# A change to a kernel

A Trainium2 kernel in raw Bass. Each change is traced through the code before it is run; then its result is given, and at the end why.

## The inputs

From the reference program:

~~~python
kernel_name = 'mk_decoder_postln_d1_seqx_r8_0f99c6'
~~~

The reference program's inputs, by name, type and shape:

~~~text
x: float32 [64, 64, 128]
ctx_1024: float32 [64, 64, 128]
L0_attn_W_dtw: float32 [64, 128]
L0_attn_W_dt: float32 [128, 64]
L0_attn_b_dt: float32 [128]
L0_attn_A_log: float32 [128, 16]
L0_attn_W_B: float32 [16, 128]
L0_attn_W_C: float32 [16, 128]
L0_attn_Dp: float32 [128]
L0_attn_ln_g: float32 [128]
L0_attn_ln_b: float32 [128]
L0_attn_W_out: float32 [128, 128]
L0_xattn_igate_kernel: float32 [384, 4]
L0_xattn_igate_bias: float32 [4]
L0_xattn_fgate_kernel: float32 [384, 4]
L0_xattn_fgate_bias: float32 [4]
L0_xattn_outnorm_scale: float32 [128]
L0_ffn_gate_w: float32 [128, 8]
L0_ffn_w1: float32 [8, 128, 512]
L0_ffn_w3: float32 [8, 128, 512]
L0_ffn_w2: float32 [8, 512, 128]
~~~

## The kernel

This version passes the check below. Parts that the changes do not touch are left out, as marked.

~~~python
import concourse.bass as bass
from concourse import mybir
from contextlib import ExitStack
def decoder_layer(nc, x_tok, x_T, ctx_tok, ctx_T, W_dtw, W_dt_T, b_dt, A_log, W_BC_T, Dp, ln_g, ln_b, W_out_T,
                  gate_kernel, gate_bias, outnorm, router_w, w1, w3, w2, out):
    f32, bf16, i32 = mybir.dt.float32, mybir.dt.bfloat16, mybir.dt.int32
    ALU, ACT, AX = mybir.AluOpType, mybir.ActivationFunctionType, mybir.AxisListType
    ds = bass.ds
# ... lines 9 to 15 stand in the diff
    TB = CH // P
    H = 4
    NT = T // P
    BIG = 1.0e30
    NR, RS = 22, 13
    ctx = ExitStack()
    with ctx:
        def sb(name, shape, dt=f32):
            return ctx.enter_context(nc.sbuf_tensor(name, shape, dt))
        def pb(name, shape):
# ... lines 26 to 43 stand in the diff
        wout = sb("wout", [D, D])
        gk = sb("gk", [P, 3, 2 * H])
# ... lines 46 to 54 stand in the diff
        gwc = sb("gwc", [D, D])
# ... lines 56 to 58 left out
        eps5 = sb("eps5", [P, 1])
# ... lines 60 to 67 stand in the diff
        h = sb("h", [P, 3, 2 * CH])
        hc = sb("hc", [P, 4, 2 * CH])
        y_sb = sb("y_sb", [D, CH])
        ysq = sb("ysq", [D, CH])
# ... lines 72 to 79 left out
        mv2 = sb("mv2", [P, TB, 2])
# ... lines 81 to 86 stand in the diff
        gates = sb("gates", [P, NCH, TB, 2 * H])
        NG = NT * H
# ... lines 89 to 98 left out
        floor_ = sb("floor_", [P, NG])
# ... lines 100 to 108 stand in the diff
        hsum = sb("hsum", [P, TB * H])
# ... lines 110 to 118 stand in the diff
        REG = T + P
        NTIL = K2 * T // P + E
        NTAB = NTIL + 1
        SPARE = NTAB - K2 * T // P
# ... lines 123 to 129 stand in the diff
        w1_sb = w1_flat[:].rearrange("p (e f) -> p e f", e=E)
        w3_sb = w3_flat[:].rearrange("p (e f) -> p e f", e=E)
# ... lines 132 to 149 left out
        destf = sb("destf", [P, K2, TB])
# ... lines 151 to 157 stand in the diff
        skip = sb("skip", [P, E])
# ... lines 159 to 177 left out
        x2_all = xT
        w2_flat = x1T_all[:, 0:E * F]
        xg_dram = nc.dram_tensor("xg_dram", (E * REG + SPARE * P, ROW), f32, kind="Internal").ap()
# ... lines 181 to 186 stand in the diff
        pC = pb("pC", [P, 2, CH])
        py = pb("py", [P, CH])
        pq = pb("pq", [P, CH])
        x_first = sem("x_first")
        x_rest = sem("x_rest")
        step_weights = sem("step_weights")
# ... lines 193 to 196 left out
        router_loaded = sem("router_loaded")
# ... lines 198 to 207 stand in the diff
        proj_made = sem("proj_made")
# ... lines 209 to 211 left out
        dl_made = sem("dl_made")
        abs_done = sem("abs_done")
        relu_done = sem("relu_done")
        exp_done = sem("exp_done")
        log_done = sem("log_done")
# ... lines 217 to 233 stand in the diff
        var_made = sem("var_made")
# ... lines 235 to 239 left out
        z_stats_done = sem("z_stats_done")
# ... lines 241 to 246 stand in the diff
        x1T_copied = sem("x1T_copied")
        g_done = sem("g_done")
        g_copied = sem("g_copied")
# ... lines 250 to 255 left out
        x1c_loaded = sem("x1c_loaded")
# ... lines 257 to 267 left out
        n_step = sem("n_step")
        hv_done = sem("hv_done")
        cen_done = sem("cen_done")
        sq_done = sem("sq_done")
        vsum_done = sem("vsum_done")
# ... lines 273 to 281 left out
        x2T_copied = sem("x2T_copied")
# ... lines 283 to 310 left out
        last_scaled = sem("last_scaled")
# ... lines 312 to 317 stand in the diff
        LW = 7
        ONE = 1
        primed = (hT_cp, log_decay_done, C_done, hv_done, ranks_read, x2_kept, share_exp_done, D_done, x2T_done, rows_done)
        def tokens(c):
            return slice(c * CH, (c + 1) * CH)
# ... lines 323 to 332 left out
        def _(sp):
# ... lines 334 to 344 left out
            for dst, src in ((dp[:], Dp), (lng[:], ln_g), (lnb[:], ln_b), (wout[:], W_out_T),
                             (gk[:], gate_kernel.rearrange("(s p) g -> p s g", p=P)),
                             (gbias[:], gate_bias.broadcast_to([P, 2 * H]))):
                sp.dma_start(dst, src).then_inc(weights_loaded, 16)
            sp.dma_start(xbuf[:], x_blocks[:, 0]).then_inc(tokens_loaded, 16)
# ... lines 350 to 366 stand in the diff
            m_v = m_dram.rearrange("(c n) (j s) -> j c n s", n=TB * H, j=2)
# ... lines 368 to 381 left out
            def load_v(c, again=True):
# ... lines 383 to 385 left out
                for b in range(TB):
                    sp.dma_start(V1[:, H * b:H * b + H, 0:S // 2],
                                 c_blocks[:, ds(c, 1), b].rearrange("p c (h e) -> p (c h) e", h=H)).then_inc(values_loaded, 16)
            def load_x1(c, again=True):
# ... lines 390 to 396 stand in the diff
                sp.dma_start(x2_all[:, ds(c * CH, CH)].rearrange("p (b d) -> p b d", b=TB),
# ... lines 398 to 450 left out
            for c in range(NCH):
                sp.dma_start(y0_all[:, c * CH:(c + 1) * CH].rearrange(v4, b=TB), y_blocks[0][:, c]).then_inc(y_in[c], 16)
            for c in range(NCH):
                sp.wait_ge(last_scaled, c + 1)
                sp.dma_start(out_blocks[:, c], y1_all[:, c * CH:(c + 1) * CH].rearrange(v4, b=TB)).then_inc(stored, 16)
# ... lines 456 to 486 stand in the diff
            def residual(c):
                pool.wait_ge(tokens_loaded, 16 * (c + 1))
                if c:
                    pool.wait_ge(z_done, c)
# ... lines 491 to 517 stand in the diff
            nc.gpsimd.memset(V1[:, :, S // 2:], 1.0).then_inc(g_const, 1)
# ... lines 519 to 534 left out
            nc.gpsimd.iota(zrow[:, :, D].bitcast(i32), pattern=[[P, E + SPARE]], base=K2 * T,
                           channel_multiplier=1).then_inc(g_const, 1)
            nc.gpsimd.affine_select(out=tri_s[:], in_=tri_s[:], compare_op=ALU.is_gt, fill=0.0, base=0,
                                    pattern=[[1, P]], channel_multiplier=-1).then_inc(g_const, 1)
# ... lines 539 to 590 left out
            for c in range(NCH):
                pool.wait_ge(y_in[c], 32)
                tok = slice(c * CH, (c + 1) * CH)
                nc.gpsimd.tensor_tensor(x2_all[:, tok], x2_all[:, tok], y1_all[:, tok], ALU.add).then_inc(last_residual_done, 1)
        @block.tensor
        def _(pe):
            pe.wait_ge(step_weights, 80)
# ... lines 598 to 655 stand in the diff
            def variance(c):
# ... lines 657 to 687 left out
# ... lines 688 to 740 stand in the diff
            pe.wait_ge(gate_step, 3)
            nc.tensor.transpose(pC[:, 0, 0:P], g_sb[:], ident[:]).then_inc(gate_step, 1)
            pe.wait_ge(gate_step, 5)
            nc.tensor.transpose(pC[:, 1, 0:P], mrow[:], ident[:]).then_inc(gate_step, 1)
            pe.wait_ge(floor_ready, 1)
            HD = D // H
            def scores(c, heads):
# ... lines 748 to 750 left out
                for hh in heads:
                    bank = (pa if hh < 2 else pB)[:, hh % 2]
                    rows = slice(HD * hh, HD * hh + HD)
# ... lines 754 to 820 left out
            with pe.Fori(0, NCH - 2) as c:
# ... lines 822 to 828 stand in the diff
                i = 4 * q + slot
                eo = pe.value_load(eoff[0:1, ds(i, 1)], **tiles)
# ... lines 831 to 883 left out
        def _(act):
# ... lines 885 to 890 left out
            def fold(c):
# ... lines 892 to 894 left out
                nc.scalar.activation(plog[:], pq[:], ACT.Abs, bias=bdt[:]).then_inc(abs_done, 1)
                nc.scalar.activation(prel[:], pq[:], ACT.Relu, bias=bdt[:]).then_inc(relu_done, 1)
            def soften(c):
                act.wait_ge(abs_done, c + 1)
# ... lines 899 to 924 stand in the diff
            def square_y(c):
# ... lines 926 to 928 left out
                nc.scalar.activation(ysq[:], pq[:], ACT.Square).then_inc(ysq_done, 1)
# ... lines 930 to 936 left out
            def z_scale(c):
                act.wait_ge(z_mean_done, c + 1)
                if c:
                    act.wait_ge(shift_done, c)
                nc.scalar.activation(lv2[:], mv2[:, :, 1], ACT.Ln, bias=eps5[:]).then_inc(z_log_done, 1)
                act.wait_ge(z_log_done, c + 1)
                nc.scalar.activation(rstd2[:], lv2[:], ACT.Exp, scale=-0.5).then_inc(z_rstd_done, 1)
            def normal_x1(c):
# ... lines 945 to 949 left out
                last.then_inc(x1_done, 1)
            def copy_x1T(c):
                act.wait_ge(x1T_done, c + 1)
# ... lines 953 to 991 stand in the diff
            nc.scalar.activation(gabs[:].rearrange(v3, h=H), fg, ACT.Abs).then_inc(gate_act_step, 1)
            act.wait_ge(gate_act_step, 1)
            nc.scalar.activation(gexp[:], gabs[:], ACT.Exp, scale=-1.0).then_inc(gate_act_step, 1)
# ... lines 995 to 997 left out
            nc.scalar.activation(floor_[:], nlog[:], ACT.Exp, scale=-1.0).then_inc(floor_ready, 1)
# ... lines 999 to 1012 stand in the diff
                    nc.scalar.activation(vrs[:], vlog[:], ACT.Exp, scale=-0.5).then_inc(vrs_done, 1)
                if back:
                    rows, _ = row_buffers(c - 1)
# ... lines 1016 to 1071 left out
            def scale_rows(c):
                act.wait_ge(last_shift_done, c + 1)
                act.wait_ge(last_residual_done, c + 1)
                for b in range(TB):
                    rows = slice((c * TB + b) * D, (c * TB + b + 1) * D)
                    last = nc.scalar.activation(y1_all[:, rows], y0_all[:, rows], ACT.Identity,
                                                scale=last_rs[c % 2][:, b:b + 1], bias=last_nm[:, c % 2, b:b + 1])
                last.then_inc(last_scaled, 1)
            for c in range(NCH):
# ... lines 1081 to 1085 left out
                nc.scalar.activation(last_rs[c % 2][:], last_lv[c % 2][:], ACT.Exp, scale=-0.5).then_inc(last_rstd_done, 1)
                if c:
                    scale_rows(c - 1)
# ... lines 1089 to 1105 stand in the diff
            nc.vector.tensor_scalar(gw[:], wout[:], lng[:], None, ALU.mult)
            nc.vector.tensor_copy(lnb_rep[:], lnb[:].to_broadcast([D, P]))
            nc.vector.tensor_scalar(diag_dp[:], ident[:], dp[:], None, ALU.mult)
            dve.wait_ge(ident_ready, 3)
            nc.vector.tensor_tensor(gkv[:], gk[:, 1], gk[:, 2], ALU.add).then_inc(proj_inputs, 1)
            dve.wait_ge(proj_made, 1)
            nc.vector.tensor_copy(gwc[:], pq[:, 0:D])
# ... lines 1113 to 1124 stand in the diff
                dve.wait_ge(u_done, K + 1)
                if K >= 3:
                    dve.wait_ge(hc_done, K - 2)
                nc.vector.tensor_tensor_scan(h[:, K % 3], bank[:].rearrange("p a t -> p (a t)"), u[:, K % 3], 0.0, ALU.mult,
                                             ALU.add).then_inc(h_done, 1)
# ... lines 1130 to 1144 left out
            def row_means(c):
                dve.wait_ge(z_stats_done, c + 1)
                if c:
                    dve.wait_ge(shift_done, c)
# ... lines 1149 to 1159 stand in the diff
                                        gbias[:].unsqueeze(1).to_broadcast([P, TB, 2 * H]), ALU.add).then_inc(g_copied, 1)
            product(0)
            for c in range(NCH + 3):
                for k in range(STEPS):
# ... lines 1164 to 1170 left out
                    if 2 <= c <= NCH + 1:
                        if k == 0:
# ... lines 1173 to 1180 stand in the diff
            gv = gates[:].rearrange("p c b g -> p (c b) g")
            dve.wait_ge(g_copied, NCH)
# ... lines 1183 to 1197 left out
            HD = D // H
            M = TB * H
            NSTEP = 8
            two = lambda v: v.rearrange("p (a m) -> p a m", a=2)
            pav = pC[:, :, 0:(M // 2) * (HD + 1)].rearrange("p a (m e) -> p a m e", e=HD + 1)
# ... lines 1203 to 1209 left out
            def weights(c, pair):
# ... lines 1211 to 1213 left out
                for hh in (2 * pair, 2 * pair + 1):
                    bank = (pa if hh < 2 else pB)[:, hh % 2, 0:TB * S].rearrange("p (b s) -> p b s", s=S)
# ... lines 1216 to 1218 left out
            def normalize(c, part):
# ... lines 1220 to 1229 left out
                if part == 2:
                    dve.wait_ge(n_step, s0 + 2)
                    nc.vector.tensor_scalar(norm[:], norm[:], 1e-6, None, ALU.add).then_inc(n_step, 1)
                if part == 3:
                    dve.wait_ge(n_step, s0 + 3)
# ... lines 1235 to 1266 stand in the diff
                    for b in range(TB):
                        last = nc.vector.bn_stats(st[:, b], z[:, b])
                    last.then_inc(n_step, 1)
# ... lines 1270 to 1415 left out
            def tlink(ins):
                steps[0] += 1
                ins.then_inc(t_step, 1)
                dve.wait_ge(t_step, steps[0])
            dve.wait_ge(idx_done, NCH)
# ... lines 1421 to 1428 stand in the diff
            tlink(nc.vector.tensor_tensor(tge, tix[:].unsqueeze(2).to_broadcast(tshape),
                                          cum[:].unsqueeze(1).to_broadcast(tshape), ALU.is_ge))
# ... lines 1431 to 1492 left out
_LAYOUT = [
    ("x_tok", lambda i: i["x"].reshape(4096, 128)),
    ("x_T", lambda i: i["x"].reshape(4096, 128).T),
    ("ctx_tok", lambda i: i["ctx_1024"].reshape(4096, 128)),
    ("ctx_T", lambda i: i["ctx_1024"].reshape(4096, 128).T),
# ... lines 1498 to 1504 stand in the diff
    ("ln_b", lambda i: i["L0_attn_ln_b"][:, None]),
    ("W_out_T", lambda i: i["L0_attn_W_out"].T),
# ... lines 1507 to 1534 left out
~~~

## The check

Each version is built for the chip and then run in the instruction-level simulator with its race detector on. The run must end, and the outputs must be finite and agree with the reference within bounds. A version can fail by a data race, a semaphore race, a deadlock, NaN or inf, wrong values, a read of memory that it has not written, or a refusal by the build. The simulator fills memory that was never written with NaN and refuses most reads of bytes that still belong to an earlier tile. The race detector takes semaphore waits and drains, with what follows from them, as order. Queue order serves between TensorE's matmuls and transposes, except in the row-tile case below; on another engine it does not order a compute instruction's write after an earlier compute instruction's read, whatever the distance. It also counts as data races, when nothing orders them, two engines on one PSUM bank and 32-partition quadrant, reads included; two matmuls from different row tiles of one tiling mode into one bank and quadrant; and two Pool instructions in which different Q7 cores both read or both write the same 16 partitions, the cores being counted from each operand's start partition. A wait on an engine's compute instruction covers its earlier compute instructions. Most reads of SBUF or PSUM bytes last written under another tensor's name are refused, padding included.

## Change 1, to the kernel above

~~~diff
--- before.py
+++ after.py
@@ -9,7 +9,7 @@
     P = 128
     D, T = x_T.shape
     S = 64
-    N = W_BC_T.shape[1] // 2
+    N = A_log.shape[1]
     R = W_dtw.shape[0]
     CH = 512
     NCH = T // CH
@@ -26,18 +26,15 @@
             return ctx.enter_context(nc.psum_tensor(name, shape, f32))
         def sem(name):
             return ctx.enter_context(nc.semaphore(name))
-        G = D * N // P
-        DG = P // N
-        SG = 32 // DG
-        STEPS = G // 2
+        STEPS = N // 2
+        N2 = 2 * N
         wdtw = sb("wdtw", [R, D])
         wdt = sb("wdt", [R, D])
         mdt = sb("mdt", [D, D])
         bdt = sb("bdt", [D, 1])
-        alog = sb("alog", [P, G])
-        Aneg = sb("Aneg", [P, G])
+        alog = sb("alog", [D, N])
+        Aneg = sb("Aneg", [D, N])
         wbc = sb("wbc", [D, 2 * N])
-        wrep = sb("wrep", [D, 2, P])
         dp = sb("dp", [D, 1])
         lng = sb("lng", [D, 1])
         lnb = sb("lnb", [D, 1])
@@ -46,9 +43,8 @@
         gkv = sb("gkv", [P, 2 * H])
         gbias = sb("gbias", [P, 2 * H])
         ident = sb("ident", [P, P])
-        ident32 = sb("ident32", [P, 32])
-        sel4 = sb("sel4", [P, 4 * P])
-        ysel = sb("ysel", [P, SG, 32])
+        part_id = sb("part_id", [96, N2], bf16)
+        sel = sb("sel", [96, N, P], bf16)
         center = sb("center", [P, P])
         onesd = sb("onesd", [D, 1])
         gw = sb("gw", [D, D])
@@ -60,8 +56,11 @@
         xT = sb("xT", [D, T])
         delta = sb("delta", [D, 2, CH])
         dx = sb("dx", [D, 2, CH])
-        Brep = sb("Brep", [P, 2, CH])
-        Crep = sb("Crep", [P, 2, CH])
+        bc_raw = sb("bc_raw", [N2, CH])
+        bc_rest = sb("bc_rest", [N2, CH])
+        bc_mid = sb("bc_mid", [N2, CH], bf16)
+        bcs = sb("bcs", [96, 2, CH], bf16)
+        Crep = sb("Crep", [P, 4, 2, CH])
         prel = sb("prel", [D, CH])
         plog = sb("plog", [D, CH])
         u = sb("u", [P, 3, 2 * CH])
@@ -81,6 +80,8 @@
         lv2 = sb("lv2", [P, TB])
         rstd2 = sb("rstd2", [P, TB])
         nm2 = sb("nm2", [P, TB])
+        minus = sb("minus", [P, TB])
+        mm2 = sb("mm2", [P, TB])
         cT_st = sb("cT_st", [D, CH])
         x1_all = sb("x1_all", [P, NCH, TB, D])
         x1T_all = sb("x1T_all", [D, T])
@@ -100,9 +101,9 @@
         maskT = sb("maskT", [P, S])
         onorm = sb("onorm", [P, D])
         x2_st = y_sb[:].rearrange("p (b d) -> p b d", b=TB)
-        x1c = sb("x1c", [P, TB, D])
+        x1c = Crep[:, 1, 1].rearrange("p (b d) -> p b d", b=TB)
         x1Tc, cTc = dx[:, 0], dx[:, 1]
-        V1 = sb("V1", [P, TB * H, S // 2 + 1])
+        V1 = hc[:, 1, 0:TB * H * (S // 2 + 1)].rearrange("p (m e) -> p m e", m=TB * H)
         lmask, Dm, Cm, mb = u[:, 0], h[:, 0], h[:, 1], hc[:, 0]
         norm = sb("norm", [P, TB * H])
         norm_inv = sb("norm_inv", [P, TB * H])
@@ -110,9 +111,9 @@
         vsum = sb("vsum", [P, TB * H])
         vlog = sb("vlog", [P, TB * H])
         vrs = sb("vrs", [P, TB * H])
-        hv = sb("hv", [P, TB * H, S // 2])
-        cen = sb("cen", [P, TB * H, S // 2])
-        sq = sb("sq", [P, TB * H, S // 2])
+        hv = Crep[:, 0, 0].rearrange("p (m e) -> p m e", m=TB * H)
+        cen = Crep[:, 0, 1].rearrange("p (m e) -> p m e", m=TB * H)
+        sq = Crep[:, 1, 0].rearrange("p (m e) -> p m e", m=TB * H)
         E, F = w1.shape[0], w1.shape[2]
         FB = F // P
         K2 = 2
@@ -123,7 +124,7 @@
         ROW = D + 2
         x2r = sb("x2r", [P, K2, TB, ROW])
         x2r_last = sb("x2r_last", [P, K2, TB, ROW])
-        x2T_st = sb("x2T_st", [D, CH])
+        x2T_st = Crep[:, 2, 0]
         rw = sb("rw", [D, E])
         w1_flat = sb("w1_flat", [D, E * F])
         w3_flat = sb("w3_flat", [D, E * F])
@@ -151,7 +152,7 @@
         regbase = sb("regbase", [P, E])
         cnt = sb("cnt", [P, E])
         kstep = sb("kstep", [P, E, T // P])
-        kcmp = sb("kcmp", [P, E, T // P])
+        kcmp = ysq[:, 0:E * T // P].rearrange("p (e t) -> p e t", e=E)
         ntl = sb("ntl", [P, E])
         cum = sb("cum", [P, E])
         onesf = sb("onesf", [P, E])
@@ -181,6 +182,7 @@
         y2_dram = nc.dram_tensor("y2_dram", (K2 * T + (E + SPARE) * P, D), f32, kind="Internal").ap()
         y_blocks = y2_dram[0:K2 * T].rearrange("(k c b p) d -> k p c b d", k=K2, p=P, b=TB)
         v4 = "p (b d) -> p b d"
+        c_dram = nc.dram_tensor("c_dram", (NCH, N, CH), f32, kind="Internal").ap()
         m_dram = nc.dram_tensor("m_dram", (NG, P), f32, kind="Internal").ap()
         pa = pb("pa", [P, 2, CH])
         pB = pb("pB", [P, 2, CH])
@@ -198,10 +200,9 @@
         ffn_loaded = sem("ffn_loaded")
         zeros_ready = sem("zeros_ready")
         ident_ready = sem("ident_ready")
-        ysel_ready = sem("ysel_ready")
-        ident32_ready = sem("ident32_ready")
+        part_id_ready = sem("part_id_ready")
+        onesd_ready = sem("onesd_ready")
         sel_ready = sem("sel_ready")
-        wrep_ready = sem("wrep_ready")
         mdt_made = sem("mdt_made")
         mdt_copied = sem("mdt_copied")
         proj_inputs = sem("proj_inputs")
@@ -217,17 +218,19 @@
         delta_done = sem("delta_done")
         dx_done = sem("dx_done")
         delta_marked = sem("delta_marked")
-        B_made = sem("B_made")
-        B_copied = sem("B_copied")
-        C_made = sem("C_made")
-        C_copied = sem("C_copied")
-        dx_spread = sem("dx_spread")
-        delta_spread = sem("delta_spread")
+        BC_made = sem("BC_made")
+        BC_kept = sem("BC_kept")
+        BC_hi_done = sem("BC_hi_done")
+        BC_rest_done = sem("BC_rest_done")
+        BC_mid_done = sem("BC_mid_done")
+        BC_lo_done = sem("BC_lo_done")
+        C_stored = sem("C_stored")
+        B_spread = sem("B_spread")
         a_ready = sem("a_ready")
         u_done = sem("u_done")
         h_done = sem("h_done")
         hc_done = sem("hc_done")
-        quad_summed = sem("quad_summed")
+        y_summed = sem("y_summed")
         y_copied = sem("y_copied")
         yc_made = sem("yc_made")
         ysq_done = sem("ysq_done")
@@ -241,6 +244,7 @@
         z_mean_done = sem("z_mean_done")
         z_log_done = sem("z_log_done")
         z_rstd_done = sem("z_rstd_done")
+        minus_done = sem("minus_done")
         shift_done = sem("shift_done")
         x1_done = sem("x1_done")
         x1T_done = sem("x1T_done")
@@ -312,6 +316,7 @@
         stored = sem("stored")
         x_in, m_in, y_out = ([sem(f"{name}{r}") for r in range(4)] for name in ("x_in", "m_in", "y_out"))
         y_in = [sem(f"y_in{c}") for c in range(NCH)]
+        C_in = [sem(f"C_in{r}") for r in range(4)]
         passed = sem("passed")
         x_blocks = x_tok.rearrange("(c b p) d -> p c b d", p=P, b=TB)
         out_blocks = out.rearrange("(c b p) d -> p c b d", p=P, b=TB)
@@ -350,17 +355,32 @@
             sp.dma_start(cT_st[:], ctx_T[:, 0:CH]).then_inc(context_loaded, 16)
             sp.dma_start(onorm[:], outnorm.broadcast_to([P, D])).then_inc(onorm_loaded, 16)
             sp.dma_start(rw[:], router_w).then_inc(router_loaded, 16)
-            for c in range(1, NCH + 1):
+            def store_C(c):
+                sp.wait_ge(BC_kept, c + 1)
+                sp.dma_start(c_dram[c], bc_raw[N:N2]).then_inc(C_stored, 16)
+            def load_C(K):
+                c, k = K // STEPS, K % STEPS
+                sp.wait_ge(C_stored, 16 * (c + 1))
+                if K >= 4:
+                    sp.wait_ge(hc_done, K - 3)
+                sp.dma_start(Crep[:, K % 4], c_dram[c:c + 1, 2 * k:2 * k + 2].broadcast_to([P, 2, CH])).then_inc(C_in[K % 4], 16)
+            def next_rows(c):
                 if c < NCH:
                     sp.wait_ge(residual_done, c)
                     sp.dma_start(xbuf[:], x_blocks[:, c]).then_inc(tokens_loaded, 16)
                 if c >= 2:
                     sp.wait_ge(g_done, c - 1)
                     sp.dma_start(cT_st[:], ctx_T[:, tokens(c - 1)]).then_inc(context_loaded, 16)
-                if c == 1:
-                    sp.dma_start(w1_sb, w1.rearrange("e d f -> d e f")).then_inc(ffn_loaded, 16)
-                if c == 2:
-                    sp.dma_start(w3_sb, w3.rearrange("e d f -> d e f")).then_inc(ffn_loaded, 16)
+            store_C(0)
+            for c in range(NCH):
+                for k in range(STEPS):
+                    load_C(STEPS * c + k)
+                    if k == 4 and c + 1 < NCH:
+                        store_C(c + 1)
+                    if k == 3 and c >= 2:
+                        next_rows(c - 1)
+            for c in (NCH - 1, NCH):
+                next_rows(c)
             sp.wait_ge(m_ready, 1)
             sp.dma_start(m_dram, mrow[:]).then_inc(m_stored, 16)
             sp.wait_ge(m_stored, 16)
@@ -390,7 +410,7 @@
                 if again:
                     sp.wait_ge(z2_done, c)
                     close_wait(sp)
-                sp.dma_start(x1c[:], x1_all[:, ds(c, 1)].rearrange("p c b d -> p (c b) d")).then_inc(x1c_loaded, 16)
+                sp.dma_start(x1c, x1_all[:, ds(c, 1)].rearrange("p c b d -> p (c b) d")).then_inc(x1c_loaded, 16)
             def keep_x2(c):
                 sp.wait_ge(x2_done, c + 1)
                 close_wait(sp)
@@ -456,31 +476,43 @@
             sp.wait_ge(stored, 16 * NCH)
         @block.gpsimd
         def _(pool):
+            nc.gpsimd.memset(part_id[:], 0.0).then_inc(zeros_ready, 1)
             nc.gpsimd.memset(ident[:], 0.0).then_inc(zeros_ready, 1)
-            nc.gpsimd.memset(ysel[:], 1.0).then_inc(zeros_ready, 1)
             nc.gpsimd.memset(eps5[:], 1e-5).then_inc(ident_ready, 1)
             pool.wait_ge(zeros_ready, 2)
+            for part in range(3):
+                if part:
+                    pool.wait_ge(part_id_ready, part)
+                v = part_id[N2 * part:N2 * (part + 1)]
+                nc.gpsimd.affine_select(out=v, in_=v, compare_op=ALU.not_equal, fill=1.0, base=0,
+                                        pattern=[[-1, N2]], channel_multiplier=1).then_inc(part_id_ready, 1)
+            pool.wait_ge(part_id_ready, 3)
             nc.gpsimd.affine_select(out=ident[:], in_=ident[:], compare_op=ALU.not_equal, fill=1.0, base=0,
                                     pattern=[[-1, P]], channel_multiplier=1).then_inc(ident_ready, 1)
-            nc.gpsimd.affine_select(out=ysel[:], in_=ysel[:], compare_op=ALU.is_ge, fill=0.0, base=0,
-                                    pattern=[[DG * N, SG], [-N, 32]], channel_multiplier=1).then_inc(ysel_ready, 1)
-            pool.wait_ge(ysel_ready, 1)
-            nc.gpsimd.affine_select(out=ysel[:], in_=ysel[:], compare_op=ALU.is_ge, fill=0.0, base=N - 1,
-                                    pattern=[[-DG * N, SG], [N, 32]], channel_multiplier=-1).then_inc(ysel_ready, 1)
-            nc.gpsimd.memset(onesd[:], 1.0 / D).then_inc(ysel_ready, 1)
+            nc.gpsimd.memset(onesd[:], 1.0 / D).then_inc(onesd_ready, 1)
+            nc.gpsimd.memset(minus[:], -1.0).then_inc(onesd_ready, 1)
             pool.wait_ge(ident_ready, 2)
             nc.gpsimd.tensor_scalar(center[:], ident[:], -1.0 / D, None, ALU.add).then_inc(ident_ready, 1)
+            pool.wait_ge(onesd_ready, 2)
+            def split_rest(c):
+                pool.wait_ge(BC_hi_done, c + 1)
+                if c:
+                    pool.wait_ge(BC_lo_done, c)
+                nc.gpsimd.tensor_tensor(bc_rest[:], bc_raw[:], bcs[0:N2, c % 2], ALU.subtract).then_inc(BC_rest_done, 1)
+            def split_lo(c):
+                pool.wait_ge(BC_mid_done, c + 1)
+                nc.gpsimd.tensor_tensor(bcs[2 * N2:3 * N2, c % 2], bc_rest[:], bc_mid[:], ALU.subtract).then_inc(BC_lo_done, 1)
             def add_delta(c):
                 pool.wait_ge(log_done, c + 1)
                 pool.wait_ge(relu_done, c + 1)
                 if c >= 2:
-                    pool.wait_ge(delta_spread, STEPS * (c - 1))
+                    pool.wait_ge(a_ready, STEPS * (c - 1))
                 nc.gpsimd.tensor_tensor(delta[:, c % 2], prel[:], plog[:], ALU.add).then_inc(delta_done, 1)
             def make_dx(c):
                 pool.wait_ge(delta_done, c + 1)
                 pool.wait_ge(x_rest if c else x_first, 16)
                 if c >= 2:
-                    pool.wait_ge(dx_spread, STEPS * (c - 1))
+                    pool.wait_ge(u_done, STEPS * (c - 1))
                 nc.gpsimd.tensor_tensor(dx[:, c % 2], delta[:, c % 2], xT[:, tokens(c)], ALU.mult).then_inc(dx_done, 1)
                 pool.wait_ge(dx_done, c + 1)
                 nc.gpsimd.memset(delta[:, c % 2, 0:CH:S], BIG).then_inc(delta_marked, 1)
@@ -491,27 +523,41 @@
                 pool.wait_ge(proj_copied, 1)
                 nc.gpsimd.tensor_tensor(xc[:], xbuf[:], cvec[:].unsqueeze(1).to_broadcast([P, TB, D]),
                                         ALU.add).then_inc(residual_done, 1)
+            def row_shift(c):
+                pool.wait_ge(z_rstd_done, c + 1)
+                nc.gpsimd.tensor_tensor(mm2[:], mv2[:, :, 0], minus[:], ALU.mult).then_inc(minus_done, 1)
+                pool.wait_ge(minus_done, c + 1)
+                if c:
+                    pool.wait_ge(x1_done, c)
+                nc.gpsimd.tensor_tensor(nm2[:], mm2[:], rstd2[:], ALU.mult).then_inc(shift_done, 1)
             def weigh_state(K):
-                c = K // STEPS
                 pool.wait_ge(h_done, K + 1)
-                pool.wait_ge(C_copied, c + 1)
+                pool.wait_ge(C_in[K % 4], 16 * (K // 4 + 1))
                 if K >= 4:
-                    pool.wait_ge(quad_summed, K // 2 - 1)
-                nc.gpsimd.tensor_tensor(hc[:, K % 4].rearrange("p (a t) -> p a t", a=2),
-                                        h[:, K % 3].rearrange("p (a t) -> p a t", a=2),
-                                        Crep[:, c % 2].unsqueeze(1).to_broadcast([P, 2, CH]), ALU.mult).then_inc(hc_done, 1)
+                    pool.wait_ge(y_summed, K - 3)
+                nc.gpsimd.tensor_tensor(hc[:, K % 4], h[:, K % 3],
+                                        Crep[:, K % 4].rearrange("p a t -> p (a t)"), ALU.mult).then_inc(hc_done, 1)
+            split_rest(0)
             add_delta(0)
             make_dx(0)
-            for c in range(NCH + 1):
+            split_lo(0)
+            for c in range(NCH + 2):
                 for k in range(STEPS):
                     if c < NCH:
                         weigh_state(STEPS * c + k)
-                    if k == 2 and c + 1 < NCH:
-                        add_delta(c + 1)
-                    if k == 3 and c + 1 < NCH:
-                        make_dx(c + 1)
-                    if k == 5 and c >= 1:
+                    if c + 1 < NCH:
+                        if k == 0:
+                            split_rest(c + 1)
+                        if k == 2:
+                            split_lo(c + 1)
+                            add_delta(c + 1)
+                        if k == 3:
+                            make_dx(c + 1)
+                    if c >= 2 and k == 1:
+                        row_shift(c - 2)
+                    if k == 5 and 1 <= c <= NCH:
                         residual(c - 1)
+            pool.wait_ge(y_summed, STEPS * NCH)
             nc.gpsimd.memset(tri[:], 1.0).then_inc(g_const, 1)
             nc.gpsimd.memset(fence[:], 0.0).then_inc(g_const, 1)
             nc.gpsimd.memset(maskT[:], 0.0).then_inc(g_const, 1)
@@ -598,58 +644,39 @@
             nc.tensor.matmul(pq[:, 0:D], wdtw[:], wdt[:], start=True, stop=True).then_inc(mdt_made, 1)
             def delta_product(c):
                 if c:
+                    pe.wait_ge(BC_kept, c + 1)
+                nc.tensor.matmul(pq[:], mdt[:], xT[:, tokens(c)], start=True, stop=True).then_inc(dl_made, 1)
+            def BC_product(c):
+                if c:
                     pe.wait_ge(x_rest, 16)
-                if c >= 4:
-                    pe.wait_ge(g_copied, c - 3)
-                nc.tensor.matmul(pq[:], mdt[:], xT[:, tokens(c)], start=True, stop=True).then_inc(dl_made, 1)
-            def B_product(c, bank):
-                pe.wait_ge(relu_done, c + 1)
-                nc.tensor.matmul(bank, wrep[:, 0], xT[:, tokens(c)], start=True, stop=True).then_inc(B_made, 1)
-            def C_product(c, bank):
-                if c:
-                    pe.wait_ge(B_copied, c + 1)
-                nc.tensor.matmul(bank, wrep[:, 1], xT[:, tokens(c)], start=True, stop=True).then_inc(C_made, 1)
-            def step_rows(K):
-                k = K % STEPS
-                return k // 2, [2 * (k % 2) + i for i in range(2)]
-            def spread_dx(K):
-                c = K // STEPS
-                q, strips = step_rows(K)
-                pe.wait_ge(dx_done, c + 1)
+                    if c >= 4:
+                        pe.wait_ge(g_copied, c - 3)
+                else:
+                    pe.wait_ge(relu_done, 1)
+                nc.tensor.matmul(pq[0:N2], wbc[:], xT[:, tokens(c)], start=True, stop=True).then_inc(BC_made, 1)
+            def spread_B(K):
+                c, k = K // STEPS, K % STEPS
+                pe.wait_ge(BC_lo_done, c + 1)
+                pe.wait_ge(BC_mid_done, c + 1)
                 if K:
                     pe.wait_ge(u_done, K)
-                for i, j in enumerate(strips):
-                    rows = slice(32 * j, 32 * j + 32)
-                    last = nc.tensor.matmul(pC[:, i], sel4[rows, q * P:(q + 1) * P], dx[rows, c % 2], start=True, stop=True)
-                last.then_inc(dx_spread, 1)
-            def spread_delta(K):
-                c = K // STEPS
-                q, strips = step_rows(K)
-                pe.wait_ge(delta_marked, c + 1)
-                if K >= 2:
-                    pe.wait_ge(h_done, K - 1)
-                bank = pB if K % 2 else pa
-                for i, j in enumerate(strips):
-                    rows = slice(32 * j, 32 * j + 32)
-                    last = nc.tensor.matmul(bank[:, i], sel4[rows, q * P:(q + 1) * P], delta[rows, c % 2], start=True,
-                                            stop=True)
-                last.then_inc(delta_spread, 1)
+                for i in range(2):
+                    last = nc.tensor.matmul(pC[:, i], sel[:, 2 * k + i], bcs[:, c % 2], start=True, stop=True)
+                last.then_inc(B_spread, 1)
             def skip_term(c):
                 if c:
                     pe.wait_ge(y_copied, c)
                 nc.tensor.matmul(py[:], diag_dp[:], xT[:, tokens(c)], start=True, stop=False)
-            def sum_quad(Q):
-                q = Q % SG
-                pe.wait_ge(hc_done, 2 * Q + 2)
-                for j in range(4):
-                    K = 2 * Q + j // 2
-                    last = nc.tensor.matmul(py[32 * j:32 * j + 32], ysel[:, q], hc[:, K % 4, (j % 2) * CH:(j % 2 + 1) * CH],
-                                            start=False, stop=(q == SG - 1))
-                last.then_inc(quad_summed, 1)
+            def sum_state(K):
+                pe.wait_ge(hc_done, K + 1)
+                for i in range(2):
+                    last = nc.tensor.matmul(py[:], ident[:], hc[:, K % 4, i * CH:(i + 1) * CH], start=False,
+                                            stop=(K % STEPS == STEPS - 1 and i == 1))
+                last.then_inc(y_summed, 1)
             def center_y(c):
                 pe.wait_ge(y_copied, c + 1)
                 if c + 2 < NCH:
-                    pe.wait_ge(C_copied, c + 3)
+                    pe.wait_ge(relu_done, c + 3)
                 else:
                     pe.wait_ge(g_copied, c - 1)
                 nc.tensor.matmul(pq[:], center[:], y_sb[:], start=True, stop=True).then_inc(yc_made, 1)
@@ -688,53 +715,45 @@
             pe.wait_ge(mdt_copied, 1)
             pe.wait_ge(x_first, 16)
             delta_product(0)
-            pe.wait_ge(wrep_ready, 1)
-            B_product(0, pB[:, 0])
-            C_product(0, pB[:, 1])
+            BC_product(0)
+            pe.wait_ge(BC_kept, 1)
             pe.wait_ge(proj_inputs, 1)
             nc.tensor.matmul(pq[:, 0:D], center[:], gw[:], start=True, stop=True)
             nc.tensor.matmul(pq[:, D:2 * D], lnb_rep[:], wout[:], start=True, stop=True).then_inc(proj_made, 1)
             pe.wait_ge(sel_ready, 1)
-            spread_dx(0)
-            spread_delta(0)
-            pe.wait_ge(B_copied, 1)
-            pe.wait_ge(C_copied, 1)
-            spread_dx(1)
-            spread_delta(1)
+            spread_B(0)
+            spread_B(1)
             pe.wait_ge(proj_copied, 1)
-            pe.wait_ge(ysel_ready, 3)
+            pe.wait_ge(onesd_ready, 2)
             for c in range(NCH + 2):
                 for k in range(STEPS):
                     K = STEPS * c + k
-                    steady = K + 2 < STEPS * NCH
-                    if steady:
-                        spread_dx(K + 2)
+                    if K + 2 < STEPS * NCH:
+                        spread_B(K + 2)
+                    if c < NCH:
+                        if k == 3:
+                            skip_term(c)
+                            sum_state(K - 3)
+                        if k >= 3:
+                            sum_state(K - 2)
+                    if 1 <= c <= NCH and k < 2:
+                        sum_state(K - 2)
                     if c + 1 < NCH:
                         if k == 1:
+                            BC_product(c + 1)
+                        if k == 2:
                             delta_product(c + 1)
-                        if k == 2:
-                            B_product(c + 1, pq[:])
-                        if k == 3:
-                            C_product(c + 1, pq[:])
                     if 1 <= c <= NCH:
                         if k == 4:
                             center_y(c - 1)
                         if k == 5:
                             variance(c - 1)
-                    if steady:
-                        spread_delta(K + 2)
                     if c >= 2 and k == 5:
                         turn_x1(c - 2)
                     if 1 <= c <= NCH and k == 6:
                         project(c - 1)
                     if c >= 2 and k == 7:
                         gate_products(c - 2)
-                    if c < NCH and k == 3:
-                        skip_term(c)
-                    if c < NCH and k in (3, 5, 7):
-                        sum_quad(SG * c + k // 2 - 1)
-                    if 1 <= c <= NCH and k == 1:
-                        sum_quad(SG * c - 1)
             pe.wait_ge(gate_step, 1)
             pe.wait_ge(g_const, 22)
             nc.tensor.matmul(pq[:, 0:NG], tri[:], lfg[:], start=True, stop=True).then_inc(gate_step, 1)
@@ -822,7 +841,7 @@
                 attend_round(c + 1)
             attend_round(NCH - 1, front=False)
             attend_round(NCH, front=False)
-            pe.wait_ge(ffn_loaded, 48)
+            pe.wait_ge(ffn_loaded, 32 * E + 16)
             pe.wait_ge(tab_done, 2)
             tiles = dict(min_val=0, max_val=(E - 1) * F)
             def up(q, slot):
@@ -899,26 +918,37 @@
                 nc.scalar.activation(plog[:], plog[:], ACT.Exp, scale=-1.0).then_inc(exp_done, 1)
                 act.wait_ge(exp_done, c + 1)
                 nc.scalar.activation(plog[:], plog[:], ACT.Ln, bias=1.0).then_inc(log_done, 1)
-            def copy_B(c, bank):
-                act.wait_ge(B_made, c + 1)
+            def keep_BC(c):
+                act.wait_ge(BC_made, c + 1)
+                if c:
+                    act.wait_ge(C_stored, 16 * c)
+                    act.wait_ge(BC_rest_done, c)
+                nc.scalar.copy(bc_raw[:], pq[0:N2]).then_inc(BC_kept, 1)
+                act.wait_ge(BC_kept, c + 1)
                 if c >= 2:
-                    act.wait_ge(u_done, STEPS * (c - 1))
-                nc.scalar.copy(Brep[:, c % 2], bank).then_inc(B_copied, 1)
-            def copy_C(c, bank):
-                act.wait_ge(C_made, c + 1)
-                if c >= 2:
-                    act.wait_ge(hc_done, STEPS * (c - 1))
-                nc.scalar.copy(Crep[:, c % 2], bank).then_inc(C_copied, 1)
+                    act.wait_ge(B_spread, STEPS * (c - 1))
+                nc.scalar.copy(bcs[0:N2, c % 2], bc_raw[:]).then_inc(BC_hi_done, 1)
+            def split_mid(c):
+                act.wait_ge(BC_rest_done, c + 1)
+                if c:
+                    act.wait_ge(BC_lo_done, c)
+                nc.scalar.copy(bc_mid[:], bc_rest[:])
+                nc.scalar.copy(bcs[N2:2 * N2, c % 2], bc_rest[:]).then_inc(BC_mid_done, 1)
             def decay_exp(K):
-                k = K % STEPS
+                c, k = K // STEPS, K % STEPS
                 bank = pB if K % 2 else pa
-                act.wait_ge(delta_spread, K + 1)
+                act.wait_ge(delta_marked, c + 1)
+                if K >= 2:
+                    act.wait_ge(h_done, K - 1)
                 for i in range(2):
-                    g = SG * (2 * (k % 2) + i) + k // 2
-                    last = nc.scalar.activation(bank[:, i], bank[:, i], ACT.Exp, scale=Aneg[:, g:g + 1])
+                    n = 2 * k + i
+                    last = nc.scalar.activation(bank[:, i], delta[:, c % 2], ACT.Exp, scale=Aneg[:, n:n + 1])
                 last.then_inc(a_ready, 1)
+            def load_weights(e):
+                act.dma_start(w1_sb[:, e], w1[e]).then_inc(ffn_loaded, 16)
+                act.dma_start(w3_sb[:, e], w3[e]).then_inc(ffn_loaded, 16)
             def copy_y(c):
-                act.wait_ge(quad_summed, SG * (c + 1))
+                act.wait_ge(y_summed, STEPS * (c + 1))
                 if c:
                     act.wait_ge(p_made, c)
                 nc.scalar.copy(y_sb[:], py[:]).then_inc(y_copied, 1)
@@ -953,39 +983,41 @@
                 nc.scalar.copy(x1T_all[:, tokens(c)], pq[:]).then_inc(x1T_copied, 1)
             act.wait_ge(ident_ready, 1)
             fold(0)
+            keep_BC(0)
             soften(0)
-            copy_B(0, pB[:, 0])
-            copy_C(0, pB[:, 1])
+            split_mid(0)
             act.wait_ge(A_ready, 1)
             decay_exp(0)
             decay_exp(1)
             for c in range(NCH + 2):
                 for k in range(STEPS):
                     K = STEPS * c + k
+                    if c + 1 < NCH and k == 1:
+                        keep_BC(c + 1)
+                    if 1 <= c <= NCH and k == 2:
+                        copy_y(c - 1)
+                    if c >= 2 and k == 2:
+                        z_scale(c - 2)
                     if c + 1 < NCH:
-                        if k == 1:
+                        if k == 2:
                             fold(c + 1)
-                        if k == 2:
+                        if k == 3:
+                            split_mid(c + 1)
                             soften(c + 1)
-                            copy_B(c + 1, pq[:])
-                        if k == 3:
-                            copy_C(c + 1, pq[:])
                     if 1 <= c <= NCH:
-                        if k == 2:
-                            copy_y(c - 1)
                         if k == 4:
                             square_y(c - 1)
                         if k == 5:
                             y_scale(c - 1)
                     if c >= 2:
-                        if k == 2:
-                            z_scale(c - 2)
                         if k == 4:
                             normal_x1(c - 2)
                         if k == 6:
                             copy_x1T(c - 2)
                     if K + 2 < STEPS * NCH:
                         decay_exp(K + 2)
+                    if k == 7 and c < E:
+                        load_weights(c)
             act.wait_ge(g_copied, NCH)
             fg = gates[:].rearrange("p c b g -> p (c b) g")[:, :, H:2 * H]
             v3 = "p (n h) -> p n h"
@@ -999,14 +1031,14 @@
             def attend_round(c, front=True, middle=True, back=True):
                 if back:
                     act.wait_ge(x2T_done, c + ONE)
-                    nc.scalar.copy(x2T_st[:], pq[:]).then_inc(x2T_copied, 1)
+                    nc.scalar.copy(x2T_st, pq[:]).then_inc(x2T_copied, 1)
                 if front:
                     act.wait_ge(log_decay_done, c + 2 + ONE)
                     act.wait_ge(C_done, c + 1 + ONE)
                     nc.scalar.activation(Dm, lmask, ACT.Exp).then_inc(D_done, 1)
                 if middle:
                     act.wait_ge(cen_done, c + 1)
-                    nc.scalar.activation(sq[:], cen[:], ACT.Square).then_inc(sq_done, 1)
+                    nc.scalar.activation(sq, cen, ACT.Square).then_inc(sq_done, 1)
                     act.wait_ge(vsum_done, c + 1)
                     nc.scalar.activation(vlog[:], vsum[:], ACT.Ln, scale=float(H) / D, bias=eps5[:]).then_inc(vlog_done, 1)
                     act.wait_ge(vlog_done, c + 1)
@@ -1089,17 +1121,8 @@
             scale_rows(NCH - 1)
         @block.vector
         def _(dve):
-            dve.wait_ge(ident_ready, 2)
-            nc.vector.tensor_reduce(ident32[:], ident[:].rearrange("p (j c) -> p c j", c=32), AX.X,
-                                    ALU.add).then_inc(ident32_ready, 1)
-            dve.wait_ge(ident32_ready, 1)
-            nc.vector.tensor_copy(sel4[:].rearrange("p (c n) -> p c n", n=N),
-                                  ident32[:].unsqueeze(2).to_broadcast([P, 32, N])).then_inc(sel_ready, 1)
-            dve.wait_ge(step_weights, 80)
-            for s in range(2):
-                last = nc.vector.tensor_copy(wrep[:, s].rearrange("p (e n) -> p e n", n=N),
-                                             wbc[:, s * N:(s + 1) * N].unsqueeze(1).to_broadcast([D, DG, N]))
-            last.then_inc(wrep_ready, 1)
+            dve.wait_ge(part_id_ready, 3)
+            nc.vector.tensor_copy(sel[:], part_id[:, 0:N].unsqueeze(2).to_broadcast([96, N, P])).then_inc(sel_ready, 1)
             dve.wait_ge(A_exp_done, 1)
             nc.vector.tensor_scalar(Aneg[:], Aneg[:], -1.0, -1e-27, ALU.mult, ALU.min).then_inc(A_ready, 1)
             dve.wait_ge(weights_loaded, 96)
@@ -1113,12 +1136,12 @@
             nc.vector.tensor_copy(cvec[:], pq[:, D:2 * D]).then_inc(proj_copied, 1)
             def product(K):
                 c = K // STEPS
-                dve.wait_ge(dx_spread, K + 1)
-                dve.wait_ge(B_copied, c + 1)
+                dve.wait_ge(B_spread, K + 1)
+                dve.wait_ge(dx_done, c + 1)
                 if K >= 3:
                     dve.wait_ge(h_done, K - 2)
-                nc.vector.tensor_tensor(u[:, K % 3].rearrange("p (a t) -> p a t", a=2), pC[:],
-                                        Brep[:, c % 2].unsqueeze(1).to_broadcast([P, 2, CH]), ALU.mult).then_inc(u_done, 1)
+                nc.vector.tensor_tensor(u[:, K % 3].rearrange("p (a t) -> p a t", a=2),
+                                        dx[:, c % 2].unsqueeze(1).to_broadcast([P, 2, CH]), pC[:], ALU.mult).then_inc(u_done, 1)
             def scan(K):
                 bank = pB if K % 2 else pa
                 dve.wait_ge(a_ready, K + 1)
@@ -1149,11 +1172,6 @@
                 for b in range(TB):
                     last = nc.vector.bn_aggr(mv2[:, b], st2[:, b])
                 last.then_inc(z_mean_done, 1)
-            def row_shift(c):
-                dve.wait_ge(z_rstd_done, c + 1)
-                if c:
-                    dve.wait_ge(x1_done, c)
-                nc.vector.scalar_tensor_tensor(nm2[:], mv2[:, :, 0], -1.0, rstd2[:], ALU.mult, ALU.mult).then_inc(shift_done, 1)
             def keep_gates(c):
                 dve.wait_ge(g_done, c + 1)
                 nc.vector.tensor_tensor(gates[:, c], pq[:, 0:TB * 2 * H].rearrange("p (b g) -> p b g", b=TB),
@@ -1173,8 +1191,6 @@
                             row_stats(c - 2)
                         if k == 1:
                             row_means(c - 2)
-                        if k == 3:
-                            row_shift(c - 2)
                     if k == 7 and 1 <= c <= NCH:
                         residual_rows(c - 1)
             v3 = "p (n h) -> p n h"
@@ -1235,32 +1251,32 @@
                     nc.vector.reciprocal(norm_inv[:], norm[:]).then_inc(n_step, 1)
                 if part == 4:
                     dve.wait_ge(n_step, s0 + 4)
-                    nc.vector.tensor_tensor(hv[:].rearrange("p (a m) e -> p a m e", a=2), pav[:, :, :, 0:HD],
+                    nc.vector.tensor_tensor(hv.rearrange("p (a m) e -> p a m e", a=2), pav[:, :, :, 0:HD],
                                             two(norm_inv[:]).unsqueeze(3).to_broadcast([P, 2, M // 2, HD]),
                                             ALU.mult).then_inc(hv_done, 1)
                 if part == 5:
                     dve.wait_ge(hv_done, c + 1 + ONE)
-                    nc.vector.tensor_reduce(hsum[:], hv[:], AX.X, ALU.add).then_inc(n_step, 1)
+                    nc.vector.tensor_reduce(hsum[:], hv, AX.X, ALU.add).then_inc(n_step, 1)
                 if part == 6:
                     dve.wait_ge(n_step, s0 + 5)
-                    nc.vector.scalar_tensor_tensor(cen[:], hsum[:].unsqueeze(2).to_broadcast([P, M, HD]), -1.0 / HD, hv[:],
+                    nc.vector.scalar_tensor_tensor(cen, hsum[:].unsqueeze(2).to_broadcast([P, M, HD]), -1.0 / HD, hv,
                                                    ALU.mult, ALU.add).then_inc(cen_done, 1)
                 if part == 7:
                     dve.wait_ge(sq_done, c + 1)
-                    nc.vector.tensor_reduce(vsum[:], sq[:], AX.X, ALU.add).then_inc(vsum_done, 1)
+                    nc.vector.tensor_reduce(vsum[:], sq, AX.X, ALU.add).then_inc(vsum_done, 1)
                 if part == 8:
                     dve.wait_ge(vrs_done, c + 1)
-                    nc.vector.tensor_tensor(cen[:], cen[:], vrs[:].unsqueeze(2).to_broadcast([P, M, HD]),
+                    nc.vector.tensor_tensor(cen, cen, vrs[:].unsqueeze(2).to_broadcast([P, M, HD]),
                                             ALU.mult).then_inc(n_step, 1)
                 if part == 9:
                     dve.wait_ge(n_step, s0 + 6)
-                    nc.vector.tensor_tensor(hv[:].rearrange("p (b h) e -> p b (h e)", b=TB),
-                                            cen[:].rearrange("p (b h) e -> p b (h e)", b=TB),
+                    nc.vector.tensor_tensor(hv.rearrange("p (b h) e -> p b (h e)", b=TB),
+                                            cen.rearrange("p (b h) e -> p b (h e)", b=TB),
                                             onorm[:].unsqueeze(1).to_broadcast([P, TB, D]), ALU.mult).then_inc(n_step, 1)
                 if part == 10:
                     dve.wait_ge(n_step, s0 + 7)
                     dve.wait_ge(x1c_loaded, 16 * c + 16)
-                    nc.vector.tensor_tensor(z[:], hv[:].rearrange("p (b h) e -> p b (h e)", b=TB), x1c[:],
+                    nc.vector.tensor_tensor(z[:], hv.rearrange("p (b h) e -> p b (h e)", b=TB), x1c,
                                             ALU.add).then_inc(z2_done, 1)
                 if part == 11:
                     dve.wait_ge(z2_done, c + 1)
@@ -1421,8 +1437,8 @@
             tlink(nc.vector.tensor_copy(zidx[:], carry[:]))
             dve.sem_inc(tab_done, 1)
             tlink(nc.vector.tensor_tensor(cnt[:], carry[:], regbase[:], ALU.subtract))
-            tlink(nc.vector.tensor_tensor(kcmp[:], cnt[:].unsqueeze(2).to_broadcast([P, E, T // P]), kstep[:], ALU.is_gt))
-            tlink(nc.vector.tensor_reduce(ntl[:], kcmp[:], AX.X, ALU.add))
+            tlink(nc.vector.tensor_tensor(kcmp, cnt[:].unsqueeze(2).to_broadcast([P, E, T // P]), kstep[:], ALU.is_gt))
+            tlink(nc.vector.tensor_reduce(ntl[:], kcmp, AX.X, ALU.add))
             tlink(nc.vector.tensor_tensor_scan(cum[:], onesf[:], ntl[:], 0.0, ALU.mult, ALU.add))
             tlink(nc.vector.tensor_scalar(skip[:], ntl[:], -float(P), float(REG), ALU.mult, ALU.add))
             tshape = [P, NTAB, E]
@@ -1498,7 +1514,7 @@
     ("W_dtw", lambda i: i["L0_attn_W_dtw"]),
     ("W_dt_T", lambda i: i["L0_attn_W_dt"].T),
     ("b_dt", lambda i: i["L0_attn_b_dt"][:, None]),
-    ("A_log", lambda i: i["L0_attn_A_log"].reshape(16, 128).T),
+    ("A_log", lambda i: i["L0_attn_A_log"]),
     ("W_BC_T", "bc"),
     ("Dp", lambda i: i["L0_attn_Dp"][:, None]),
     ("ln_g", lambda i: i["L0_attn_ln_g"][:, None]),
~~~

### Trace

1. The diff in order.
- Sizes: `N` from `A_log` (16), `STEPS = N // 2` = 8, `N2` = 32; `G`, `DG`, `SG` go.
- SBUF: `wrep`, `ident32`, `sel4`, `ysel`, `Brep` go; `part_id`, `sel`, `bc_raw`, `bc_rest`, `bc_mid`, `bcs`, four-slot `Crep`, `minus`, `mm2` come. `x1c`, `hv`, `cen`, `sq`, `x2T_st` become views of `Crep`, `V1` of `hc`, `kcmp` of `ysq`.
- DRAM `c_dram`; semaphores for BC, C, `part_id`, `onesd`, `minus`.
- SP: `store_C`, `load_C`, `next_rows`; weight loads move to ACT.
- Pool: new constant setup, `split_rest`, `split_lo`, `row_shift`, `weigh_state` per step.
- PE: `BC_product`, `spread_B`, `sum_state`.
- ACT: `keep_BC`, `split_mid`, `decay_exp` reading `delta` from SBUF.
- DVE: prologue without `ident32`/`sel4`/`wrep`, `product` from `dx` and `pC`, `row_shift` removed.
- The layout entry of `A_log` loses its `.reshape(16, 128).T`.

2. Space. Removed per partition: 1024 + 128 + 2048 + 512 + 4096 + 4096 + 2048 (`x1c`) + 2112 (`V1`) + 6144 + 2048 + `kcmp` (128·E). Added: 64 + 4096 + 2048 + 2048 + 1024 + 2048 + 16384 + 32 = 27744. With E = 8 the removal is 25280, so growth is about 2.4 KiB. The total cannot be formed because many allocations are left out.

3. Pool constants. `part_id` and `ident` are zeroed with `zeros_ready` 1 and 2, and `pool.wait_ge(zeros_ready, 2)` orders the selects on other cores' partitions. Selects start at partitions 0, 32 and 64, each writing a 32×32 identity and raising `part_id_ready` to 1, 2, 3. Only after `pool.wait_ge(part_id_ready, 3)` is the `affine_select` on `ident` issued, raising `ident_ready` to 2 (`eps5` gave 1). `center` gives 3.

4. DVE prologue. The removed block began with `dve.wait_ge(ident_ready, 2)`. Which later reads relied on it? The new order is `dve.wait_ge(part_id_ready, 3)`, the copy into `sel`, `dve.wait_ge(A_exp_done, 1)`, `Aneg`, `dve.wait_ge(weights_loaded, 96)`, `gw`, `lnb_rep`, then `nc.vector.tensor_scalar(diag_dp[:], ident[:], dp[:], None, ALU.mult)`, and only after it `dve.wait_ge(ident_ready, 3)`. The line numbers are contiguous here, so no hidden wait stands between.

5. Does another wait cover `ident`? `part_id_ready` 3 covers Pool instructions up to the third select, including the memset of `ident`, but the select on `ident` comes later. `weights_loaded` 96 counts six SP loads of inputs. `A_exp_done` comes from ACT's opening lines, left out; the first printed `ident_ready` wait on ACT is for 1, which is only `eps5`, and it comes before `fold(0)`. `Aneg` has no need of `ident`. No printed edge reaches the select, so Pool's write of `ident` and DVE's read are unordered. The Trainium skill says the engines run in parallel and synchronize only through semaphores, so likely arrival times do not order them.

6. `sel` and `spread_B`. `sel[p, n, :]` is 1 where p mod 32 equals n, so K = 96 sums hi, mid and lo rows of B. `sel_ready` and `BC_lo_done`, `BC_mid_done` precede it. `spread_B(1)` waits `u_done` 1 from `product(0)`; `spread_B(10)` waits `u_done` 10. `pC` is free each time. `product` has one PSUM input, `pC`, which the Trainium skill permits (at most one tensor from PSUM).

7. `bc_raw`, `bcs`. For c = 1, `keep_BC` waits `C_stored` 16 and `BC_rest_done` 1; that last one follows `BC_hi_done` 1, so ACT's own earlier read is covered too. For c = 2 it waits `B_spread` 8 before slot 0 is overwritten. `split_mid` waits `BC_lo_done` c, protecting `bc_mid`; `split_rest` waits it for `bc_rest`. `split_lo` writes partitions 64 to 95 after `BC_mid_done`, behind the same `B_spread` wait. These close.

8. `pq`. `delta_product(c)` for c ≥ 1 waits `BC_kept` c+1, `BC_product(0)` waits `relu_done` 1, `center_y` waits `relu_done` c+3, and later `BC_product` waits `g_copied` c−3. Each previous reader has finished.

9. C rows. K = 0 waits `C_stored` 16; K = 4 waits `hc_done` 1; K = 63 waits `hc_done` 60. `weigh_state(63)` waits `C_in[3]` at 16·16 = 256, the sixteenth load of that slot. One load per slot is in flight, so counts do not mix. `next_rows` runs 1 to 6 inside the loop (c = 2 to 7), then 7 and 8.

10. Scan banks. `decay_exp(K)` waits `h_done` K−1, so scan K−2 has left its bank. `add_delta(2)` waits `a_ready` 8, and `make_dx(2)` waits `u_done` 8. `delta_marked` covers the marker memset.

11. `py`. At c = 0, k = 3 PE sums states 0 and 1, then 2 to 5 through k = 7, then 6 and 7 at c = 1, k = 0 and 1. ACT's `copy_y(0)` waits `y_summed` 8 at k = 2, before `skip_term(1)` at k = 3, which waits `y_copied` 1. `weigh_state(4)` waits `y_summed` 1, available at k = 3. No cycle shows.

12. Pool's `row_shift(0)` at c = 2, k = 1 waits `z_rstd_done`, made by ACT at k = 2. ACT needs `y_summed` 16, whose states Pool has weighed already, and `BC_rest_done` from an earlier trip. DVE can scan two steps ahead. `mm2` reuse is ordered since `z_scale` waits `shift_done`. No deadlock.

13. Aliases. Pool waits `y_summed` 64 before the ones go into `V1`. `ffn_loaded` reaches 32·E + 16 if the remaining load still gives 16, on a line left out. PE's use of `ident` in `sum_state` is behind `pe.wait_ge(onesd_ready, 2)`, later on Pool than the select, so PE is covered while DVE is not.

14. Weighing. The only fault found is the removed `ident_ready` 2 wait: the `diag_dp` read of `ident` races with Pool's `affine_select`. It occurs in the prologue and is unordered on every schedule unless a hidden ACT line waits on `ident_ready` 2, which the printed wait for 1 makes unlikely. The remaining doubt is space and those hidden lines. The forecast is a data race.

Verdict before the run: it fails with a data race (chance of passing: 9 in 100).

### Result

The version failed with a data race.

~~~text
RaceCondition: Single-core race (core 0)
READ(ident) without proper synchronization with prior op WRITE(ident) which is Pool instruction #12, but this READ is only synchronized with Pool instructions through #11.
Prior Instruction I-750 :  PL TensorScalarAffineSelect out=[dt.float32@ident_set:[[128, 128], [1, 128]]] in=[R[Pool_val_1065353216_751], dt.float32@ident_set:[[128, 128], [1, 128]]] base=0 pattern=[[-1, 128]] channel_multiplier=1 compare_op=AluOpType.not_equal fill_value=nan  update:S[ident_ready]++1
Current Instruction I-4698 : DVE TensorScalarPtr out=[dt.float32@diag_dp_set:[[128, 128], [1, 128]]] in=[dt.float32@ident_set:[[128, 128], [1, 128]], dt.float32@dp_set:[[1, 128], [1, 1]]] op0=AluOpType.mult reverse0=False op1=AluOpType.bypass reverse1=False apply_transpose=False is_tensor_scalar_addr=False is_scalar_tensor_tensor=False is_tensor_tensor_scan=False negate_second_output=False 
~~~

## Trying a fix

Steps 4 and 5 found it. The `READ(ident)` by I-4698 is the `diag_dp` line; Pool #12, I-750, is the `affine_select` on `ident`, and #11 is the third `part_id` select. Raising the printed `ident_ready` 3 wait above that read covers both `ident` and `center`.

~~~diff
--- before.py
+++ after.py
@@ -1129,6 +1129,6 @@
             nc.vector.tensor_scalar(gw[:], wout[:], lng[:], None, ALU.mult)
             nc.vector.tensor_copy(lnb_rep[:], lnb[:].to_broadcast([D, P]))
+            dve.wait_ge(ident_ready, 3)
             nc.vector.tensor_scalar(diag_dp[:], ident[:], dp[:], None, ALU.mult)
-            dve.wait_ge(ident_ready, 3)
             nc.vector.tensor_tensor(gkv[:], gk[:, 1], gk[:, 2], ALU.add).then_inc(proj_inputs, 1)
             dve.wait_ge(proj_made, 1)
~~~

Count 3 comes from `center`, which Pool issues after the `ident` select raised `ident_ready` to 2, so the wait orders the read. Pool reaches 3 without waiting on DVE, so no cycle appears, and no count or space changes. The run stopped in the prologue, so a later fault in the aliases of `Crep` and `hc`, or in the left-out waits, may still be hidden. Chance of passing: 72 in 100.

The patched version failed with a data race.

~~~text
RaceCondition: Serialization hazard (Pool instruction with Q7 core 4 writing SBUF partitions 64-79 then Pool instruction with Q7 core 0 writing SBUF partitions 64-79): the earlier instruction is Pool instruction #19 and engine Pool is only synchronized with Pool instructions through #18 when the current instruction issues; two Q7 cores both reading, or both writing, the same 16 SBUF partitions at the same time can corrupt data and hang the Pool engine (seen on trn2 hardware). Make the Pool engine wait for the earlier instruction's completion before it issues the current one.
Earlier instruction:
I-767 :  PL Memset wait:S[dx_done]>=1 out=[dt.float32@delta_set:[[1024, 128], [64, 8]]] mode=Const constant=1900671690  update:S[delta_marked]++1
Current instruction:
[cut]
~~~

### A second try, on top of the first

The first fault is gone: the run passes the `ident` read, and a second fault that it hid now shows. Pool instruction #19, I-767, is the `memset` of `delta` in `make_dx(0)`; `dx_done` 1 covers only #18. The current instruction is cut, but #20 is `split_lo(0)`, which the change added. Its output `bcs[2 * N2:3 * N2]` starts at partition 64, so core 0 writes partitions 64-79, which core 4 writes in #19. The same slip stands in the loop: `split_lo(c)` follows `weigh_state(8c - 6)`, which writes one slot of `hc` on all 128 partitions, and `add_delta(c)` follows it without a wait on `BC_lo_done`. A repair has to order both sides. Inside `split_lo`, a wait on `delta_marked` 1 or `hc_done` 8c - 5 covers everything earlier, and a wait on `BC_lo_done` c + 1 covers what follows.

~~~diff
--- before.py
+++ after.py
@@ -502,5 +502,10 @@
             def split_lo(c):
                 pool.wait_ge(BC_mid_done, c + 1)
+                if c:
+                    pool.wait_ge(hc_done, STEPS * (c - 1) + 3)
+                else:
+                    pool.wait_ge(delta_marked, 1)
                 nc.gpsimd.tensor_tensor(bcs[2 * N2:3 * N2, c % 2], bc_rest[:], bc_mid[:], ALU.subtract).then_inc(BC_lo_done, 1)
+                pool.wait_ge(BC_lo_done, c + 1)
             def add_delta(c):
                 pool.wait_ge(log_done, c + 1)
~~~

For c = 1 the count is 3, raised by `weigh_state(2)`, the instruction just before; for c = 7 it is 51, raised by `weigh_state(50)`. Each wait names a Pool instruction already issued, so none adds a cycle. The `part_id` selects are already ordered by their own counts. What remains is a fault later in the run, in the views of `Crep` and `hc` or in left-out lines. Chance of passing: 70 in 100.

The patched version passed the check.

The run confirms both repairs together, in the simulator and not on a chip. The patch cures the second fault, since it orders `split_lo` against Pool work on either side. For c of 1 or more the closing wait could stand in `add_delta(c)` instead, which comes next in the loop. At c = 0 it could not, because `add_delta(0)` is issued before `split_lo(0)` and would wait for ever. After `split_lo(0)` the closing wait closes no printed gap, since `weigh_state(0)` is already behind `BC_lo_done` through `B_spread`. The loop waits were not tested alone.

## Why change 1 failed

The rule for `ident` is the checker's: only semaphore waits and drains, with what follows from them, order two engines here. Before the change, `dve.wait_ge(ident_ready, 2)` at the head of the vector program protected the `diag_dp` line.

The second rule is also the checker's. Two Pool instructions in which different Q7 cores both read or both write the same 16 partitions need a wait or an explicit drain between them, with cores counted from each operand's start partition. Queue order does not serve. No printed Pool compute line of the passing kernel starts at a partition other than 0. In the printed lines the need came with the change: the `part_id` selects have their waits, and `split_lo` had none for it.

A chip could be harmed too. The Trainium skill's architecture overview calls unsynchronized concurrent access to the same memory a real hazard. An early read of `ident` would find zeros on the diagonal and lose the `dp` skip term. How often the weight loads would hide this is not run. The core hazard is real on trn2.

The trace in hindsight. Steps 4 and 5 decided the first fault: the removed wait, then the search for another edge to the select on `ident`. The first result also settles step 5's doubt about hidden ACT lines: they carry no such edge.

Step 7 is false in "These close." It followed the data through the waits but did not count the Q7 cores of `split_lo`, whose output starts at partition 64. The second message cuts its current instruction, but core 0 writing partitions 64-79 right after #19 fits only `split_lo(0)` among the printed lines, and the patch that orders it passed. For that reason "The only fault found" in step 14 was one short.

Step 2 assumed E = 8; its sums, 25280 and 27744, recount correctly, and the build took the space. Step 13's `ffn_loaded` total rested on a left-out load; the patched version ran to its end with it.

To carry over. When a change removes a setup block together with the wait at its head, list every later read on that engine that relied on the wait, and compare the replacement semaphore's last increment with the producer's place in its queue. For Pool operands that start at a partition other than 0, recount the cores as well, against the Pool instructions before and after.
